# A change to a kernel

A Trainium2 kernel in Tile. Each change is traced through the code before it is run; then its result is given, and at the end why.

## The inputs

The reference program's inputs, by name, type and shape:

~~~text
L0_attn_hidden_states: float32 [16, 256, 128]
L0_attn_Wq: float32 [128, 128]
L0_attn_Wk: float32 [128, 128]
L0_attn_Wv: float32 [128, 128]
L0_attn_conv_q: float32 [128, 4]
L0_attn_conv_k: float32 [128, 4]
L0_attn_conv_v: float32 [128, 4]
L0_attn_Wb: float32 [4, 128]
L0_attn_Wmix: float32 [4, 128]
L0_attn_norm_w: float32 [32]
L0_attn_Wo: float32 [128, 128]
L0_ffn_Wq: float32 [128, 128]
L0_ffn_bq: float32 [128]
L0_ffn_Wk: float32 [128, 128]
L0_ffn_bk: float32 [128]
L0_ffn_Wv: float32 [128, 128]
L0_ffn_bv: float32 [128]
L0_ffn_Wo: float32 [128, 128]
L0_ffn_bo: float32 [128]
L0_ffn_gW: float32 [128, 8]
L0_ffn_gb: float32 [8]
L0_ffn_W1: float32 [8, 128, 256]
L0_ffn_b1: float32 [8, 256]
L0_ffn_W2: float32 [8, 256, 128]
L0_ffn_b2: float32 [8, 128]
L0_ffn_ln1_g: float32 [128]
L0_ffn_ln1_b: float32 [128]
L0_ffn_ln2_g: float32 [128]
L0_ffn_ln2_b: float32 [128]
L1_attn_w_in: float32 [128, 512]
L1_attn_conv_w: float32 [256, 1, 4]
L1_attn_conv_b: float32 [256]
L1_attn_w_B: float32 [256, 16]
L1_attn_w_C: float32 [16, 256]
L1_attn_w_out: float32 [256, 128]
L1_ffn_Wg: float32 [8, 128]
L1_ffn_W1: float32 [8, 256, 128]
L1_ffn_W2: float32 [8, 128, 256]
L1_ffn_W3: float32 [8, 256, 128]
L2_attn_w1: float32 [128, 128]
L2_attn_w2: float32 [128, 128]
L2_attn_v: float32 [128, 1]
L2_ffn_centroids: float32 [8, 128]
L2_ffn_ln_g: float32 [128]
L2_ffn_ln_b: float32 [128]
L2_ffn_w1: float32 [8, 128, 512]
L2_ffn_b1: float32 [8, 512]
L2_ffn_w2: float32 [8, 512, 128]
L2_ffn_b2: float32 [8, 128]
L3_attn_pos_embed: float32 [4, 256, 128]
L3_attn_W_Q: float32 [16, 128, 64]
L3_attn_b_Q: float32 [16, 64]
L3_attn_W_K: float32 [16, 128, 64]
L3_attn_b_K: float32 [16, 64]
L3_attn_W_V: float32 [16, 128, 64]
L3_attn_b_V: float32 [16, 64]
L3_attn_W_O: float32 [16, 64, 128]
L3_attn_b_O: float32 [128]
L3_ffn_gate_w: float32 [6, 128]
L3_ffn_gate_b: float32 [6]
L3_ffn_ew1: float32 [6, 128, 128]
L3_ffn_ew2: float32 [6, 128, 128]
L3_ffn_ew3: float32 [6, 128, 128]
L3_ffn_fc1: float32 [128, 128]
L3_ffn_fc2: float32 [128, 128]
L3_ffn_fc3: float32 [128, 128]
~~~

## The kernel

This version passes the check below. Parts that the changes do not touch are left out, as marked.

~~~python
from contextlib import ExitStack, contextmanager
import numpy as np
import concourse.bass as bass
import concourse.tile as tile
from concourse import mybir
from concourse.ap import dram_disjoint_views
FP = mybir.dt.float32
FR = mybir.dt.float32r
HP = mybir.dt.float16
I32 = mybir.dt.int32
AF = mybir.ActivationFunctionType
ALU = mybir.AluOpType
# ... lines 13 to 17 left out
NTL = NT // P
# ... lines 19 to 22 left out
def _consts():
# ... lines 24 to 34 left out
    c["utri"] = np.triu(np.ones((P, P), np.float32), 1)
# ... lines 36 to 122 left out
class Ctx:
    pass
def rsqrt(K, pool, x, n, eps, scale=1.0, tag="rs"):
# ... lines 126 to 138 left out
def load(K, pool, name, shape=None, eng=None, tag=None):
# ... lines 140 to 147 left out
def load_split(K, pool, name, scale=WS, cols=None):
# ... lines 149 to 159 left out
def split(K, pool, t, name, scale=WS, out=None):
# ... lines 161 to 167 left out
def mm3(K, out, l, r, start=True, stop=True, place=False):
# ... lines 169 to 176 left out
def bank(K, lane=None):
    K.turn += 1
    if lane is None:
        lane = K.lane[K.turn % len(K.lane)]
    return K.ps.tile([P, 512], FP, name=f"ps{lane}", bufs=K.banks[lane])
@contextmanager
def lane(K, *lanes):
    old, K.lane = K.lane, lanes
    yield
    K.lane = old
def lanes(K, es, *n):
    K.ps = es.enter_context(K.tc.tile_pool(name=f"psum{K.turn}", bufs=1, space=PSUM))
    K.banks, K.lane = n, (0, 1)
# ... lines 190 to 212 left out
def x_normal(K, out, x, ln, blk, eng=0):
# ... lines 214 to 220 left out
def ln_rows(K, wk, x, g, b, tag, eng=None):
# ... lines 222 to 227 left out
def transposed_parts(K, pool, x, tag, bufs=None, place=False):
    nc = K.nc
    n = x.shape[1]
    ps = bank(K)[:, : 128 * n]
# ... lines 232 to 248 left out
class Dispatch:
    def __init__(self, K, es, E, name):
        nc = K.nc
        self.K, self.E = K, E
# ... lines 253 to 258 left out
        self.run = p.tile([P, E], FP, name=name + "_run")
        nc.gpsimd.memset(self.run, 0.0)
        self.pos = p.tile([P, NTL, 2], I32, name=name + "_pos")
        self.w = p.tile([P, NTL, 2], FP, name=name + "_w")
        self.ex = p.tile([P, 2, NTL], FP, name=name + "_e")
# ... lines 264 to 268 left out
    def scatter(self, rows, idx):
        self.K.nc.gpsimd.indirect_dma_start(
            out=self.views[self.nv], out_offset=bass.IndirectOffsetOnAxis(ap=idx, axis=0), in_=rows, in_offset=None
# ... lines 272 to 274 left out
        K, wk = self.K, self.wk
# ... lines 276 to 290 left out
    def place(self, blk, sel, rows):
        K, wk, E = self.K, self.wk, self.E
# ... lines 293 to 295 left out
        ps = bank(K)
        n = 4 * E
        bf = both.rearrange("p j e -> p (j e)")
        nc.tensor.matmul(ps[:, 0:n], K.utri, bf, start=True, stop=True)
# ... lines 300 to 303 left out
        nc.vector.tensor_tensor(base[:, 0], self.run, self.ecap, ALU.add)
        for j in range(4):
            nc.vector.tensor_tensor(base[:, j + 1], base[:, j], tot[:, j], ALU.add)
        nc.vector.tensor_tensor(self.run, base[:, 4], self.ecap, ALU.subtract)
# ... lines 308 to 313 left out
        nc.vector.tensor_reduce(self.ex[:, :, js], pf, AX.X, ALU.add)
# ... lines 315 to 321 left out
    def table(self, wk):
        K, E = self.K, self.E
        nc = K.nc
        tf = wk.tile([P, E, 2], FP, name="tailf")
        nc.vector.tensor_tensor(
            tf, self.etail.rearrange("p (e h) -> p e h", h=2), self.run.unsqueeze(2).to_broadcast([P, E, 2]), ALU.add
# ... lines 328 to 336 left out
        nc.vector.tensor_scalar(ni, self.run, 255.0, None, ALU.add)
# ... lines 338 to 366 left out
        exf = self.ex.rearrange("p s j -> p (s j)").unsqueeze(2).to_broadcast([P, n, E])
# ... lines 368 to 385 left out
        K = self.K
# ... lines 387 to 401 left out
class Delta:
# ... lines 403 to 405 left out
        self.K = K
# ... lines 407 to 439 left out
    def prepare(self, half, xn, G):
        K, wk = self.K, self.wk
# ... lines 442 to 448 left out
        for i in range(3):
# ... lines 450 to 460 left out
            yield
        kT, vT = acts[1:]
        ps = bank(K)
        mm3(K, ps, self.bm, parts(xn))
        th = wk.tile([P, 512], FP, name="thb")
        nc.scalar.activation(th, ps, AF.Tanh, scale=0.5 / WS)
# ... lines 467 to 470 left out
        yield
# ... lines 472 to 481 left out
        yield
# ... lines 483 to 486 left out
        yield
        for b in range(2):
# ... lines 489 to 499 left out
            yield
# ... lines 501 to 506 left out
            yield
# ... lines 508 to 512 left out
            yield
    def solve(self, G):
        K, wk = self.K, self.wk
# ... lines 516 to 518 left out
        for j in range(1, 31):
# ... lines 520 to 525 left out
            if j % 2 == 0:
                yield
        nc.vector.transpose(G.AT, A)
    def product(self, blocks, eng, rhs):
        K = self.K
        d = self.bd()
        bd_expand(K, eng, d, blocks)
        ps = bank(K).rearrange("p (n c) -> p n c", c=64)
# ... lines 534 to 536 left out
    def finish1(self, G, F):
        K, wk = self.K, self.wk
# ... lines 539 to 545 left out
        ps = self.product(G.AT[:, :, cs].rearrange("p i n -> p n i"), nc.scalar, vk)
        F.uw = wk.tile([P, 8, 2, 32], FP, name="uw", bufs=2)
        nc.scalar.activation(F.uw.rearrange("p n a i -> p (n a i)"), ps.rearrange("p n c -> p (n c)"), AF.Copy)
        yield
    def finish2(self, G, F):
        K, wk = self.K, self.wk
        nc = K.nc
        ps = self.product(F.kH, nc.vector, F.uw)
# ... lines 554 to 561 left out
        yield
    def finish3(self, G, F):
        K, wk = self.K, self.wk
        nc = K.nc
        ps = self.product(F.QK, nc.scalar, F.uw)
# ... lines 567 to 574 left out
        yield
# ... lines 576 to 578 left out
        for n in range(1, 7):
# ... lines 580 to 582 left out
            yield
        ps = bank(K, 5)[:, :224].rearrange("p (n v) -> p n v", n=7)
# ... lines 585 to 587 left out
        yield
    def finish5(self, G, F):
        K, wk = self.K, self.wk
# ... lines 591 to 596 left out
        yield
# ... lines 598 to 605 left out
        yield
    def finish6(self, G, F):
        K, wk = self.K, self.wk
        nc = K.nc
        oT = F.oT
        ps = bank(K, 5)
# ... lines 612 to 616 left out
        yield
    def begin(self, G, XNT):
        K, wk = self.K, self.wk
# ... lines 620 to 622 left out
        for half in range(2):
# ... lines 624 to 627 left out
            yield from self.prepare(half, xn, G)
        yield from self.solve(G)
    def finish(self, G):
        F = [Ctx() for _ in range(4)]
# ... lines 632 to 634 left out
        for t in range(4 + len(stages) - 1):
            for i in reversed(range(len(stages))):
                if 0 <= t - i < 4:
                    yield from stages[i](G, F[t - i])
    def run(self, XNT):
        G = [Ctx() for _ in range(4)]
        for g in range(4):
            G[g].g = g
            yield from self.begin(G[g], XNT)
            if g:
                yield from self.finish(G[g - 1])
        yield from self.finish(G[3])
def in_place(K, i):
    if K.mark:
        K.tc.add_manual_dep(i.ins, K.mark, K.after, reason="keeps its place beside other work")
class Beside:
    def __init__(self, K, pieces, lane):
        self.K, self.pieces, self.lane, self.n, self.done = K, pieces, lane, 0, False
    def until(self, n):
        while self.n < n and not self.done:
            with lane(self.K, self.lane):
                self.done = next(self.pieces, self) is self
            self.n += 1
class Attn0:
    def __init__(self, K, es, vec):
        nc = K.nc
        self.K = K
# ... lines 662 to 700 left out
    def project(self, C, blk, side):
        K, wk = self.K, self.wk
        nc = K.nc
        ps = bank(K)
        mm3(K, ps, (self.q, self.k)[side], parts(C.xn))
# ... lines 706 to 713 left out
    def queries(self, C, blk):
        K = self.K
        C.q = self.wk.tile([P, 4, 512], HP, name="stk")
        for r in range(4):
            K.nc.sync.dma_start(C.q[32 * r : 32 * r + 32], self.stacks(blk, 0)[:, :, r, :])
    def values(self, b, xn):
        K = self.K
# ... lines 721 to 733 left out
    def step(self, n, ev, at, Q, z):
        K, wk = self.K, self.wk
        nc = K.nc
        b, half = n // 2 % 2, n % 2
        S = Ctx()
# ... lines 739 to 762 left out
        def exps(g, r):
# ... lines 764 to 769 left out
            K.mark = nc.scalar.activation(pt, ps, AF.Exp, scale=1.0 / (WS * WS)).ins.name
# ... lines 771 to 807 left out
        K, wk = self.K, self.wk
# ... lines 809 to 816 left out
    def run(self, enter, first, done, beside):
        K, wk = self.K, self.wk
        plan = []
        def ev(t, f, on=1):
            plan.append((t, len(plan), f, on))
        for blk in range(NB):
            C = Ctx()
            C.z = {}
            def start(C=C, blk=blk):
                C.xn, C.xr = first(blk)
            t0 = 32 * blk
            ev(12 * blk - 25, lambda blk=blk: enter(blk))
            ev(t0 - 22, start)
            for side in (1, 0):
                ev(t0 - 20 - side, lambda C=C, blk=blk, side=side: self.project(C, blk, side))
            ev(t0 - 14, lambda C=C, blk=blk: self.queries(C, blk))
            for b in range(2):
                def vals(C=C, b=b):
                    self.values(b, C.xn)
                    C.z[b] = wk.tile([P, 2, P], FP, name="z")
                ev(t0 + 16 * b + 4.2, vals)
                for half in range(2):
                    self.step(4 * blk + 2 * b + half, ev, t0 + 16 * b + 8 * half, lambda C=C: C.q, lambda C=C, b=b: C.z[b])
                ev(t0 + 16 * b + 22, lambda C=C, b=b: self.out(b, C.z[b], C.xr))
            ev(t0 + 40, lambda C=C, blk=blk: done(blk, C.xr), 4)
        for t, _, f, on in sorted(plan, key=lambda e: e[:2]):
            beside(t)
            with lane(K, on):
                f()
    def gates(self, blk, dsp, x1, keep):
        K, wk = self.K, self.wk
# ... lines 848 to 885 left out
def l0_experts(K, es, dsp, dr):
# ... lines 887 to 893 left out
    T = [Ctx() for _ in range(MT)]
    n = dr.n
    def enter(t):
        dr.until(n + 4 * t)
        T[t].xt = transposed_parts(K, wk, dsp.tile(wk, t), "ext")
    def hidden(t):
# ... lines 900 to 907 left out
        for f in range(2):
            K.mark = nc.scalar.activation(
                hT[:, f, :], hp[:, 256 * f : 256 * f + 256], AF.Relu, bias=b1[:, bass.ds(ea + f, 1)], scale=1.0 / WS
            ).ins.name
# ... lines 912 to 926 left out
def layer0(K, stages):
    nc, tc = K.nc, K.tc
    xd = K.ap["x"]
    XNT = K.nc.dram_tensor("xnt0_d", [NB, P, 1024], HP, kind="Internal").ap()
# ... lines 931 to 933 left out
    with ExitStack() as es:
# ... lines 935 to 943 left out
        with lane(K, 0):
            with ExitStack() as ea:
# ... lines 946 to 964 left out
                dr = Beside(K, dl.run(XNT), 3)
                if "nodelta" in stages:
                    dr.done = True
                at.run(enter, first, done, lambda t: dr.until((t - 10) * 0.9))
            with ExitStack() as ee, lane(K, 0, 1):
# ... lines 970 to 972 left out
        with lane(K, 0):
            for blk in range(NB):
                rows = K.X[:, 4 * blk : 4 * blk + 4, :]
                nc.sync.dma_start(rows, blk_rows(KD, blk))
                dr.until(dr.n + 12)
# ... lines 978 to 980 left out
        dr.until(10000)
# ... lines 982 to 1003 left out
def onehot_slots(K, wk, lo, hi, name="oh"):
# ... lines 1005 to 1011 left out
def l1_route(K, st, wk, XNT, mx):
# ... lines 1013 to 1015 left out
    ps = bank(K)
# ... lines 1017 to 1022 left out
    ps = bank(K)
# ... lines 1024 to 1044 left out
    def search(v, first, rounds, tag):
        base = st.tile([P, 1], FP, name=tag)
        nc.vector.memset(base, first)
        for r in reversed(range(rounds)):
# ... lines 1049 to 1062 left out
            K.mark = nc.tensor.matmul(ps[:, 0:4], same, cv, start=True, stop=True).ins.name
            mx.until(mx.n + 1)
# ... lines 1065 to 1084 left out
    ps = bank(K)
# ... lines 1086 to 1091 left out
    ps = bank(K)
# ... lines 1093 to 1096 left out
    M = st.tile([P, E], FP, name="maxp")
# ... lines 1098 to 1103 left out
    C, _, _ = prefix(K, st, wk, eq, E, "pe")
    nc.vector.tensor_tensor(C, C, bc(R[:, 1]), ALU.is_le)
    nc.vector.tensor_tensor(C, C, eq, ALU.mult)
    nc.vector.tensor_tensor(sel, sel, C, ALU.add)
    C, lo, hi = prefix(K, st, wk, sel, E, "ps")
    idx = st.tile([P, E, 4], I32, name="idx1")
    slots(K, st, wk, C, lo, hi, E, idx, "s1")
    return idx, M
def prefix(K, st, wk, x, E, tag):
    nc = K.nc
    C = st.tile([P, E, 32], FP, name=tag + "C")
    nc.vector.tensor_tensor_scan(
        C.rearrange("p e w -> p (e w)"), K.carry[:, 0 : 32 * E], x.rearrange("p e w -> p (e w)"), 0.0, ALU.mult, ALU.add
    )
    t16 = wk.tile([P, E], HP, name=tag + "t")
    nc.vector.tensor_copy(t16, C[:, :, 31])
    ps = bank(K)
    nc.tensor.matmul(ps[:, 0:E], K.utri, t16, start=True, stop=True)
    lo = st.tile([P, E], FP, name=tag + "lo")
    nc.vector.tensor_copy(lo, ps[:, 0:E])
    nc.vector.tensor_tensor(C, C, lo.unsqueeze(2).to_broadcast([P, E, 32]), ALU.add)
    hi = st.tile([P, E], FP, name=tag + "hi")
    nc.vector.tensor_copy(hi, C[:, :, 31])
    return C, lo, hi
def slots(K, st, wk, C, lo, hi, E, idx, tag):
    nc = K.nc
    R = st.tile([P, E, 33], HP, name=tag + "R")
    nc.vector.tensor_copy(R[:, :, 0:32], C)
    nc.vector.tensor_copy(R[:, :, 32:33], K.pix.unsqueeze(1).to_broadcast([P, E, 1]))
    for e0 in range(0, E, 2):
        ps = bank(K)
# ... lines 1135 to 1146 left out
        nc.vector.scalar_tensor_tensor(idx[:, es], cw[:, :, :, 32], 32.0, n, ALU.mult, ALU.add)
def l1_mixer(K, wp, wk, XNT, S):
# ... lines 1149 to 1176 left out
    yield
    H = []
    for half in range(2):
        xcs = []
        for c in range(4):
            blk = 2 * c + half
            xc = wk.tile([P, 2, 512], FP, name="xc", bufs=4)
            for ch in range(2):
# ... lines 1185 to 1193 left out
                yield
# ... lines 1195 to 1205 left out
    for blk in range(NB):
        c, half = blk // 2, blk % 2
        yz = wk.tile([P, 2, 512], FP, name="yz")
        for ch in range(2):
# ... lines 1210 to 1214 left out
            yield
# ... lines 1216 to 1225 left out
    yield
def l1_experts(K, wp, wk, idx, M, XND, YD, mx):
# ... lines 1228 to 1234 left out
    for e in range(8):
        G = wk.tile([P, 4, D], FP, name="G", bufs=3)
        for t in range(4):
            nc.gpsimd.indirect_dma_start(out=G[:, t, :], out_offset=None, in_=XND, in_offset=bass.IndirectOffsetOnAxis(ap=idx[:, e, t : t + 1], axis=0))
# ... lines 1239 to 1242 left out
        ex = wk.tile([P, 4], FP, name="ex")
        zs = wk.tile([P, 1], FP, name="zs")
        nc.scalar.activation(ex, sp[:, 0:32].rearrange("p (t e) -> p t e", e=8)[:, :, e], AF.Exp, bias=nM[:, e : e + 1], scale=1.0 / WS, accum_out=zs)
# ... lines 1246 to 1249 left out
        nc.vector.tensor_scalar(ex, ex, rz, None, ALU.mult)
        hT = wk.tile([P, 2, 512], FP, name="hT1")
        for f in range(2):
# ... lines 1253 to 1257 left out
            K.mark = nc.scalar.activation(th, h1, AF.Tanh, scale=0.5 / WS).ins.name
            nc.vector.scalar_tensor_tensor(th, th, 1.0, h1, ALU.add, ALU.mult)
            nc.vector.tensor_tensor(hT[:, f], th, h3, ALU.mult)
            mx.until(mx.n + 1)
# ... lines 1262 to 1264 left out
        for t in range(4):
# ... lines 1266 to 1268 left out
            nc.vector.tensor_scalar(y[:, t], yp[:, s], ex[:, t : t + 1], None, ALU.mult)
            i = nc.gpsimd.indirect_dma_start(
                out=YD[t], out_offset=bass.IndirectOffsetOnAxis(ap=idx[:, e, t : t + 1], axis=0), in_=y[:, t, :], in_offset=None, compute_op=ALU.add
            )
            for o in last:
                K.tc.add_manual_dep(i.ins, o, K.after, reason="adds to the same rows in turn")
            new.append(i.ins.name)
        last = new
def layer1(K, stages):
# ... lines 1278 to 1280 left out
    with ExitStack() as es:
# ... lines 1282 to 1285 left out
        nc.gpsimd.memset(z, 0.0)
        for b in range(NB):
            nc.sync.dma_start(rows_of(YB[512 * b : 512 * b + 512, :]), z.rearrange("p (j d) -> p j d", d=D))
        YD = dram_disjoint_views(YB, 4)
        XNT = st.tile([P, 2, NT], HP, name="XNT1")
        S = nc.dram_tensor("s1_d", [NT, D], FP, kind="Internal").ap()
        for blk in range(NB):
            xb = K.X[:, 4 * blk : 4 * blk + 4, :]
            if blk % 4 == 0:
                ln = x_stats(K, wk, blk)
            xn = wk.tile([P, 4, D], FP, name="xn1")
            x_normal(K, xn, xb, ln, blk, 1)
            nc.sync.dma_start(rows_of(XND[512 * blk : 512 * blk + 512, :]), xn)
            ps = bank(K)
            for j in range(4):
                nc.tensor.transpose(ps[:, 128 * j : 128 * j + 128], xn[:, j, :], K.ident)
            s = slice(512 * blk, 512 * blk + 512)
            nc.scalar.activation(XNT[:, 0, s], ps, AF.Copy)
            nc.vector.tensor_tensor(XNT[:, 1, s], ps, XNT[:, 0, s], ALU.subtract)
        mx = Beside(K, l1_mixer(K, st, wk, XNT, S), 1)
        mx.done = "g1" in stages
        mx.until(6)
        if "s1" not in stages:
            with lane(K, 0):
                idx, M = l1_route(K, st, wk, XNT, mx)
            with lane(K, 0, 2):
                l1_experts(K, st, wk, idx, M, XND, YD, mx)
        mx.until(1000)
        K.mark = None
        for blk in range(NB):
            rows = K.X[:, 4 * blk : 4 * blk + 4, :]
            sb = wk.tile([P, 4, D], FP, name="sb1")
            if "g1" not in stages:
                nc.sync.dma_start(sb, rows_of(S[512 * blk : 512 * blk + 512, :]))
            if "s1" in stages:
                nc.vector.tensor_copy(rows, sb)
                continue
            g = wk.tile([P, 4, D], FP, name="g1", bufs=3)
            nc.sync.dma_start(g, rows_of(YB[512 * blk : 512 * blk + 512, :]))
            silu_half(K, wk, g, g)
            if "g1" in stages:
                nc.vector.tensor_copy(rows, g)
                continue
            nc.vector.tensor_tensor(g, g, sb, ALU.mult)
            nc.gpsimd.tensor_tensor(rows, rows, g, ALU.add)
class Balanced:
    def __init__(self, K, st, wk, S):
        nc = K.nc
        self.K, self.st, self.wk = K, st, wk
        self.dig = load_row(K, st, "dig4", 60)
        self.full = st.tile([P, 32], FP, name="c512")
        nc.gpsimd.memset(self.full, 512.0)
        si = S.bitcast(I32)
        key = st.tile([P, 8, 32], I32, name="key2")
        nc.vector.tensor_scalar(key, si, 31, -(1 << 31), ALU.arith_shift_right, ALU.bitwise_or)
        nc.vector.tensor_tensor(key, key, si, ALU.bitwise_xor)
        h = st.tile([P, 8, 32], I32, name="half2")
        self.hi = st.tile([P, 8, 32], FP, name="hi2")
        self.lo = st.tile([P, 8, 32], FP, name="lo2")
        nc.vector.tensor_scalar(h, key, 16, None, ALU.logical_shift_right)
        nc.vector.tensor_copy(self.hi, h)
        nc.vector.tensor_scalar(key, key, 0xFFFF, None, ALU.bitwise_and)
        nc.vector.tensor_copy(self.lo, key)
    def search(self, v, first, tag, beside):
        K, wk = self.K, self.wk
        nc = K.nc
        base = wk.tile([P, 1], FP, name=tag)
        nc.vector.memset(base, first)
        for r in range(4):
            ge = wk.tile([P, 15, 32], HP, name="ge")
            nc.vector.scalar_tensor_tensor(
                ge,
                v.unsqueeze(1).to_broadcast([P, 15, 32]),
                base,
                self.dig[:, 15 * r : 15 * r + 15].unsqueeze(2).to_broadcast([P, 15, 32]),
                ALU.subtract,
                ALU.is_ge,
            )
            ps = bank(K)[:, 0:120]
            gv = ge.rearrange("p n (a b) -> p a n b", a=4)
# ... lines 1366 to 1372 stand in the diff
            nc.vector.tensor_scalar(cnt, cnt, 511.5, None, ALU.is_ge, ALU.add, accum_out=dg)
            nc.vector.scalar_tensor_tensor(base, dg, 16.0 ** (3 - r), base, ALU.mult, ALU.add)
        return base
    def take(self, e, idx, beside):
        K, wk = self.K, self.wk
        nc = K.nc
        hi, lo = self.hi[:, e], self.lo[:, e]
        sel = wk.tile([P, 1, 32], FP, name="sel2")
        s = sel[:, 0]
        if e == 7:
            nc.vector.tensor_scalar(s, hi, 0.0, None, ALU.is_ge)
        else:
            H = self.search(hi, 0.0, "bh", beside)
            v = wk.tile([P, 32], FP, name="v2")
            t = wk.tile([P, 32], FP, name="t2")
            nc.vector.tensor_scalar(t, hi, H, None, ALU.is_equal)
            nc.vector.scalar_tensor_tensor(v, lo, 1.0, t, ALU.add, ALU.mult)
            nc.vector.tensor_scalar(t, hi, H, 70000.0, ALU.is_gt, ALU.mult)
            nc.vector.tensor_tensor(v, v, t, ALU.add)
            L = self.search(v, 1.0, "bl", beside)
            eq = wk.tile([P, 32], FP, name="eq2")
            n = wk.tile([P, 2], HP, name="n2")
            C = wk.tile([P, 32], FP, name="C2")
            nf = wk.tile([P, 1], FP, name="nf2")
            nc.vector.tensor_scalar(eq, v, L, None, ALU.is_equal)
            nc.vector.tensor_scalar(s, v, L, None, ALU.is_gt, ALU.add, accum_out=nf)
            nc.vector.tensor_copy(n[:, 0:1], nf)
            nc.vector.tensor_tensor_scan(C, K.carry[:, 0:32], eq, 0.0, ALU.mult, ALU.add)
# ... lines 1401 to 1407 stand in the diff
            nc.vector.tensor_tensor(C, C, eq, ALU.mult)
            nc.vector.tensor_tensor(s, s, C, ALU.add)
            rest = self.hi[:, e + 1 :]
            nc.vector.scalar_tensor_tensor(rest, sel.to_broadcast([P, 7 - e, 32]), -1e6, rest, ALU.mult, ALU.add)
        C, lo, hi = prefix(K, wk, wk, sel, 1, "p2")
        slots(K, wk, wk, C, lo, hi, 1, idx, "s2")
class Local:
    def __init__(self, K, es, XN, XNT, S):
        nc = K.nc
        self.K, self.XN, self.XNT, self.S = K, XN, XNT, S
        wp = es.enter_context(K.tc.tile_pool(name="l2a", bufs=1))
        self.wk = es.enter_context(K.tc.tile_pool(name="l2aw", bufs=2))
        self.w = load_split(K, wp, "l2_w12")
        self.v = load(K, wp, "l2_v")
        self.band = load(K, wp, "band")
        self.sel = load(K, wp, "sel16")
        self.pq = []
        for i in range(2):
            p = wp.tile([P, 2, 272], FP, name=f"PT{i}")
            q = wp.tile([P, 2, 288], FP, name=f"QT{i}")
            nc.gpsimd.memset(p[:, :, 0:7], 0.0)
            nc.gpsimd.memset(p[:, :, 263:], 0.0)
            nc.gpsimd.memset(q[:, :, 0:15], 0.0)
            nc.gpsimd.memset(q[:, :, 271:], 0.0)
            self.pq.append((p, q))
    def project(self, blk, B):
        K = self.K
        B.pq = p, q = self.pq[blk % 2]
        xt = parts(self.XNT, slice(512 * blk, 512 * blk + 512))
        for i, dst in enumerate((q[:, :, 15:271], p[:, :, 7:263])):
            ps = bank(K)
            mm3(K, ps, cut(self.w, slice(128 * i, 128 * i + 128)), xt, place=True)
            K.nc.scalar.activation(dst, ps.rearrange("p (b t) -> p b t", b=2), AF.Copy, scale=1.0 / WS)
        yield
    def run(self):
        B = [Ctx() for _ in range(NB)]
        for t in range(NB + 2):
            todo = [f(t - i, B[t - i]) for i, f in ((2, self.mix), (1, self.scores), (0, self.project)) if 0 <= t - i < NB]
            while todo:
                for g in list(todo):
                    if next(g, self) is self:
                        todo.remove(g)
                    else:
                        yield
    def scores(self, blk, B):
        K, wk = self.K, self.wk
        nc = K.nc
        PT, QT = B.pq
        ss = bank(K)
        for b in range(2):
            p = PT[:, b].rearrange("p (k m) -> p m k", m=16).unsqueeze(3).to_broadcast([P, 16, 17, 16])
            q = QT[:, b]
            win = bass.AP(tensor=q.tensor, offset=q.offset, ap=[q.ap[0], [1, 16], [16, 17], [1, 16]])
            for h in range(2):
                A = wk.tile([P, 8, 17, 16], FP, name="A2", bufs=3)
                ms = slice(8 * h, 8 * h + 8)
                nc.gpsimd.tensor_tensor(A, p[:, ms], win[:, ms], ALU.add)
                nc.scalar.activation(A, A, AF.Tanh)
                Af = A.rearrange("p m k i -> p m (k i)")
                for i in range(2):
                    for c in range(4):
                        m = 8 * h + 2 * c + i
                        o = nc.tensor.matmul(
                            ss[32 * c : 32 * c + 32, 256 * b : 256 * b + 256],
                            self.v[:, 2 * h + i],
                            Af[:, m - 8 * h, 15 - m : 271 - m],
                            start=(h == 0 and i == 0),
                            stop=(h == 1 and i == 1),
                            tile_position=(0, 32 * c),
                        )
                        in_place(K, o)
                yield
        B.sc = wk.tile([P, 512], FP, name="sc2")
        nc.scalar.activation(B.sc, ss, AF.Copy)
    def mix(self, blk, B):
        K, wk = self.K, self.wk
        nc = K.nc
        sc = B.sc
        ps = bank(K)
        for j in range(4):
# ... lines 1488 to 1497 left out
        yield
        ps = bank(K)
# ... lines 1500 to 1503 left out
        yield
        ws = bank(K)
        in_place(K, nc.tensor.matmul(ws, self.sel, wT, start=True, stop=True))
        op = bank(K)
        for b in range(2):
            bd = wk.tile([P, 2, 256], FP, name="bd2")
            nc.vector.tensor_tensor(
                bd, ws[:, 256 * b : 256 * b + 256].unsqueeze(1).to_broadcast([P, 2, 256]), self.band.rearrange("p (i t) -> p i t", i=2), ALU.mult
            )
            for t in range(2):
                j = 2 * b + t
                for i in range(2):
                    o = nc.tensor.matmul(
                        op[:, 128 * j : 128 * j + 128], bd[:, i, 128 * t : 128 * t + 128], self.XN[:, 4 * blk + 2 * b + i], start=(i == 0), stop=(i == 1)
                    )
                    in_place(K, o)
            yield
        o = wk.tile([P, 4, D], FP, name="o2")
        nc.vector.tensor_tensor(o, op.rearrange("p (j d) -> p j d", j=4), rz.unsqueeze(2).to_broadcast([P, 4, D]), ALU.mult)
        nc.sync.dma_start(rows_of(self.S[512 * blk : 512 * blk + 512, :]), o)
class Experts2:
    def __init__(self, K, es, ND, gb, gW):
        nc = K.nc
        self.K, self.ND = K, ND
        wp = es.enter_context(K.tc.tile_pool(name="l2e", bufs=1))
        self.wk = es.enter_context(K.tc.tile_pool(name="l2ew", bufs=2))
        self.w1 = tuple(wp.tile([P, 4096], HP, name="l2_w1" + n) for n in ("_hi", "_lo"))
        self.b1 = load(K, wp, "l2_b1")
        ps = bank(K)
        for c in range(8):
            s = slice(512 * c, 512 * c + 512)
            t = K.wtmp.tile([P, 512], FP, name="wtmp")
            nc.sync.dma_start(t, K.ap["l2_w1"][:, s])
            for f in range(4):
                nc.tensor.matmul(ps[:, 4 * c + f : 4 * c + f + 1], t[:, 128 * f : 128 * f + 128], gb[:, 1:2], start=True, stop=True)
            split(K, None, t, None, gW, cut(self.w1, s))
        nc.vector.tensor_tensor(self.b1, self.b1, ps[:, 0:32], ALU.add)
        self.w2 = load(K, wp, "l2_w2")
        self.b2 = load_row(K, wp, "l2_b2", 8 * D)
        nc.gpsimd.tensor_scalar(self.b2, self.b2, 0.5, None, ALU.mult)
        self.YD = nc.dram_tensor("y2_d", [NT, D], FP, kind="Internal").ap()
        self.views = dram_disjoint_views(self.YD, 32)
    def run(self, e, idx):
        K, wk = self.K, self.wk
        nc = K.nc
        G = wk.tile([P, 4, D], FP, name="G2")
        for t in range(4):
            nc.gpsimd.indirect_dma_start(out=G[:, t, :], out_offset=None, in_=self.ND, in_offset=bass.IndirectOffsetOnAxis(ap=idx[:, 0, t : t + 1], axis=0))
        xt = transposed_parts(K, wk, G, "xgt2", place=True)
        yield
        hT = [wk.tile([P, 512], FP, name="hT2", bufs=5) for _ in range(4)]
        for f in range(4):
            hp = bank(K)
            c = 512 * e + 128 * f
            mm3(K, hp, cut(self.w1, slice(c, c + 128)), parts(xt), place=True)
            b1 = self.b1[:, 4 * e + f : 4 * e + f + 1]
            nc.scalar.activation(hT[f], hp, AF.Gelu_apprx_tanh, bias=b1, scale=1.0 / WS)
            yield
        yp = bank(K)
        y = wk.tile([P, 4, D], FP, name="y2")
        for t in range(4):
            s = slice(128 * t, 128 * t + 128)
            for f in range(4):
                in_place(K, nc.tensor.matmul(yp[:, s], hT[f][:, s], self.w2[:, (4 * e + f) * D : (4 * e + f + 1) * D], start=(f == 0), stop=(f == 3)))
            yield
        nc.vector.scalar_tensor_tensor(
            y, yp.rearrange("p (t d) -> p t d", t=4), 0.5, self.b2[:, e * D : (e + 1) * D].unsqueeze(1).to_broadcast([P, 4, D]), ALU.mult, ALU.add
        )
        for t in range(4):
            nc.gpsimd.indirect_dma_start(
                out=self.views[4 * e + t], out_offset=bass.IndirectOffsetOnAxis(ap=idx[:, 0, t : t + 1], axis=0), in_=y[:, t, :], in_offset=None
            )
        yield
def layer2(K, stages):
    nc, tc = K.nc, K.tc
    ND = nc.dram_tensor("nrm2_d", [NT, D], FP, kind="Internal").ap()
    RD = nc.dram_tensor("r2_d", [NTL, P], FP, kind="Internal").ap()
    with ExitStack() as es:
        lanes(K, es, 2, 3, 3)
        st = es.enter_context(tc.tile_pool(name="l2st", bufs=1))
        wk = es.enter_context(tc.tile_pool(name="l2wk", bufs=2))
        XN = st.tile([P, NTL, D], FP, name="XN2")
        XNT = st.tile([P, 2, NT], HP, name="XNT2")
        S = nc.dram_tensor("s2_d", [NT, D], FP, kind="Internal").ap()
# ... lines 1588 to 1593 stand in the diff
            xb = K.X[:, js, :]
            if blk % 4 == 0:
                r, m, mv = x_stats(K, wk, blk)
                v = wk.tile([P, 16], FP, name="lxw")
                nc.vector.tensor_tensor(v, mv[:, :, 1], r, ALU.mult)
                nc.vector.tensor_tensor(v, v, r, ALU.mult)
                r2 = rsqrt(K, wk, v, 16, 1e-5, tag="ly")
                nc.vector.tensor_copy(R2[:, 4 * blk : 4 * blk + 16], r2)
                rr, mm = (wk.tile([P, 16], FP, name="lx" + n) for n in "ab")
                nc.vector.tensor_tensor(rr, r, r2, ALU.mult)
                nc.vector.tensor_tensor(mm, m, r2, ALU.mult)
            xn = XN[:, js, :]
            x_normal(K, xn, xb, (r, m), blk, 1)
            nm = wk.tile([P, 4, D], FP, name="nm2")
            x_normal(K, nm, xb, (rr, mm), blk, 1)
            nc.sync.dma_start(rows_of(ND[512 * blk : 512 * blk + 512, :]), nm)
            ps = bank(K)
            for j in range(4):
                nc.tensor.transpose(ps[:, 128 * j : 128 * j + 128], xn[:, j, :], K.ident)
            s = slice(512 * blk, 512 * blk + 512)
            nc.scalar.activation(XNT[:, 0, s], ps, AF.Copy)
            nc.vector.tensor_tensor(XNT[:, 1, s], ps, XNT[:, 0, s], ALU.subtract)
        ps = bank(K)[0:NTL, 0:P]
        nc.tensor.transpose(ps, R2, K.ident)
        rT = st.tile([NTL, P], FP, name="R2T")
        nc.scalar.activation(rT, ps, AF.Copy)
        nc.sync.dma_start(RD, rT)
        rw = st.tile([P, 32], FP, name="R2W")
        nc.sync.dma_start(rw, RD.rearrange("j (a w) -> (j a) w", w=32))
        cf = load(K, st, "l2_cen")
        cen = split(K, st, cf, "cen2", gW)
        ps = bank(K)
        nc.tensor.matmul(ps[:, 256:264], gb[:, 1:2].to_broadcast([P, P]), cf, start=True, stop=True)
        cb = st.tile([P, 8], FP, name="cenb")
        nc.scalar.activation(cb, ps[:, 256:264], AF.Copy, scale=WS)
        for w in range(32):
            mm3(K, ps[:, 8 * w : 8 * w + 8], (XNT[:, 0, w::32], XNT[:, 1, w::32]), cen)
        S8 = st.tile([P, 8, 32], FP, name="s82")
        nc.vector.tensor_tensor(S8, ps[:, 0:256].rearrange("p (w e) -> p e w", e=8), rw.unsqueeze(1).to_broadcast([P, 8, 32]), ALU.mult)
        nc.vector.tensor_tensor(S8, S8, cb.unsqueeze(2).to_broadcast([P, 8, 32]), ALU.add)
        at = Local(K, es, XN, XNT, S)
# ... lines 1635 to 1654 stand in the diff
        for blk in range(NB):
            js = slice(4 * blk, 4 * blk + 4)
            rows = K.X[:, js, :]
            sb = wk.tile([P, 4, D], FP, name="sb2")
            if "g2" not in stages:
                nc.sync.dma_start(sb, rows_of(S[512 * blk : 512 * blk + 512, :]))
            if "s2" in stages:
                nc.vector.tensor_copy(rows, sb)
                continue
            g = wk.tile([P, 4, D], FP, name="g2")
            nc.sync.dma_start(g, rows_of(ex.YD[512 * blk : 512 * blk + 512, :]))
            nc.vector.scalar_tensor_tensor(g, XN[:, js], 0.5, g, ALU.mult, ALU.add)
            silu_half(K, wk, g, g)
            if "g2" in stages:
                nc.vector.tensor_copy(rows, g)
                continue
            nc.vector.tensor_tensor(g, g, sb, ALU.mult)
            nc.gpsimd.tensor_tensor(rows, rows, g, ALU.add)
class Heads:
    def __init__(self, K, es, SD):
        nc = K.nc
        self.K, self.SD = K, SD
        wp = es.enter_context(K.tc.tile_pool(name="l3a", bufs=1))
        self.wk = es.enter_context(K.tc.tile_pool(name="l3aw", bufs=2))
        self.wq, self.wk_, self.wv = (load_split(K, wp, "l3_w" + n) for n in "qkv")
        self.b = load(K, wp, "l3_bqk")
        nc.gpsimd.tensor_scalar(self.b, self.b, WS, None, ALU.mult)
        bv = load(K, wp, "l3_bv")
        self.wo = load(K, wp, "l3_wo")
        bo = load_row(K, wp, "l3_bo", D)
        ps = bank(K)
        for c in range(8):
            nc.tensor.matmul(ps[:, 0:D], bv[:, c : c + 1].to_broadcast([P, P]), self.wo[:, c * D : (c + 1) * D], start=(c == 0), stop=(c == 7))
        self.bo = wp.tile([P, D], FP, name="l3_bo_t")
        nc.vector.tensor_tensor(self.bo, ps[:, 0:D], bo, ALU.add)
        up = load(K, wp, "up")
        self.up = wp.tile([P, P], HP, name="up16")
        nc.gpsimd.tensor_copy(self.up, up)
        self.big = wp.tile([P, P], HP, name="big16")
        nc.gpsimd.tensor_scalar(self.big, K.ident, 60000.0, None, ALU.mult)
        sp = load(K, wp, "spread")
        self.spread = wp.tile([P, 2, P], HP, name="spread16")
        nc.gpsimd.tensor_copy(self.spread.rearrange("p i q -> p (i q)"), sp)
        self.kpad = []
        for i in range(4):
            t = wp.tile([P, 2, 2, 2, 256], HP, name=f"kp{i}")
            nc.gpsimd.memset(t, 0.0)
            self.kpad.append(t)
        self.rz = []
        for i in range(3):
            t = wp.tile([P, 2, P], FP, name=f"rz3_{i}")
            nc.gpsimd.memset(t, 0.0)
            self.rz.append(t)
        self.n = 0
    def keys(self, c, xn):
        K, wk = self.K, self.wk
        nc = K.nc
        s = slice(128 * c, 128 * c + 128)
        q, k = (wk.tile([P, 2, 512], HP, name=n + "3", bufs=4 if n == "q" else 2) for n in "qk")
        for t, w, b in ((q, self.wq, self.b[:, c : c + 1]), (k, self.wk_, self.b[:, 8 + c : 9 + c])):
            ps = bank(K)
            mm3(K, ps, cut(w, s), parts(xn))
            nc.scalar.activation(t[:, 0], ps, AF.Identity, bias=b)
            nc.vector.scalar_tensor_tensor(t[:, 1], ps, b, t[:, 0], ALU.add, ALU.subtract)
        kp = self.kpad[self.n % 4]
        self.n += 1
        for h in range(2):
            r = slice(64 * h, 64 * h + 64)
            nc.sync.dma_start(kp[r, :, h].rearrange("p a b t -> p a (b t)"), k[r])
        return q, kp
    def values(self, xn, b):
        K, wk = self.K, self.wk
        V = wk.tile([P, 2, 1024], FP, name="V3")
        for kt in range(2):
            s = slice(256 * b + 128 * kt, 256 * b + 128 * kt + 128)
            for i in range(2):
                ps = bank(K)
                mm3(K, ps, parts(xn, s), cut(self.wv, slice(512 * i, 512 * i + 512)))
                K.nc.scalar.activation(V[:, kt, 512 * i : 512 * i + 512], ps, AF.Copy, scale=1.0 / WS)
        return V
    def scores(self, q, kp, b, rz, i):
        K, wk = self.K, self.wk
        nc = K.nc
        s1, s0 = bank(K), bank(K)
        for qt, ps in ((1, s1), (0, s0)):
# ... lines 1740 to 1748 left out
        for qt, ps, o in ((1, s1, 0), (0, s0, 512)):
# ... lines 1750 to 1758 left out
        K, wk = self.K, self.wk
# ... lines 1760 to 1773 left out
        K, wk = self.K, self.wk
# ... lines 1775 to 1805 left out
        K, wk = self.K, self.wk
# ... lines 1807 to 1814 left out
    def run(self, XNT):
        K = self.K
        groups = [(blk, g, b) for blk in range(NB) for g in range(4) for b in range(2)]
        qk, V, Z, todo = {}, {}, {}, []
        for n, (blk, g, b) in enumerate(groups):
            if b == 0:
                for bb, gg in ((blk, g), divmod(4 * blk + g + 1, 4)):
                    if (bb, gg) not in qk and bb < NB:
                        qk[bb, gg] = [self.keys(2 * gg + i, XNT[:, bb]) for i in range(2)]
            if g == 0:
                V[b] = self.values(XNT[:, blk], b)
                Z[b] = self.wk.tile([P, 8, 256], FP, name="Z3")
            rz = self.rz[n % 3]
            pts = []
            for i in range(2):
                E = self.scores(*qk[blk, g][i], b, rz, i)
                for f in todo:
                    f()
                todo = [lambda E=E, pts=pts: pts.append(self.turned(E))]
            last = lambda g=g, V=V[b], pts=pts, rz=rz, Z=Z[b]: self.mix(g, V, pts, rz, Z)
            todo.append(last)
            if g == 3:
                todo.append(lambda t=512 * blk + 256 * b, Z=Z[b]: self.out(t, Z))
        for f in todo:
            f()
# ... lines 1840 to 1850 left out
        self.K, self.dsp, self.ZD = K, dsp, ZD
# ... lines 1852 to 1862 left out
        K, wk, dsp = self.K, self.wk, self.dsp
# ... lines 1864 to 1886 left out
        K, wk = self.K, self.wk
# ... lines 1888 to 1900 left out
        K, wk, dsp = self.K, self.wk, self.dsp
# ... lines 1902 to 1919 left out
def layer3(K, stages):
    nc, tc = K.nc, K.tc
    SD = nc.dram_tensor("s3_d", [NT, D], FP, kind="Internal").ap()
    with ExitStack() as es:
# ... lines 1924 to 1926 left out
        XNT = st.tile([P, NB, 2, 512], HP, name="XNT3")
        ZD = nc.dram_tensor("z3_d", [NT, D], FP, kind="Internal").ap()
        dsp = Dispatch(K, es, 6, "mo3")
        ex = Experts3(K, es, dsp, ZD)
        at = Heads(K, es, SD)
        with lane(K, 0):
            for blk in range(NB):
# ... lines 1934 to 1942 left out
                if "s3" not in stages:
                    ex.gates(blk, xn, XNT[:, blk])
                    ex.shared(blk, XNT[:, blk])
            if "s3" not in stages:
                ex.experts()
        if "g3" not in stages:
            with lane(K, 1):
                at.run(XNT)
# ... lines 1951 to 1968 left out
def program(tc, nc, stages=(), **ap):
    K = Ctx()
    K.tc, K.nc, K.ap = tc, nc, ap
    with ExitStack() as es:
        cst = es.enter_context(tc.tile_pool(name="cst", bufs=1))
        K.turn = 0
        K.mark = None
        K.after = mybir.DependencyInfo(mybir.DependencyClass.Sync, mybir.DependencyReason.DATA)
        K.wtmp = es.enter_context(tc.tile_pool(name="wtmp", bufs=2))
        def open_x():
            K.X = es.enter_context(tc.tile_pool(name="xp", bufs=1, side="right")).tile([P, NTL, D], FP, name="X")
        K.open_x = open_x
        K.ident = load(K, cst, "ident")
        K.iota = load(K, cst, "iota")
        K.mtix = load(K, cst, "mtix")
        u = load(K, cst, "utri")
        K.utri = cst.tile([P, P], HP, name="utri16")
        nc.gpsimd.tensor_copy(K.utri, u)
        K.ones16 = cst.tile([P, P], HP, name="ones16")
        nc.gpsimd.memset(K.ones16, 1.0)
        K.ones32 = cst.tile([P, P], FP, name="ones32")
        nc.gpsimd.memset(K.ones32, 1.0)
        K.slot16 = cst.tile([P, 512], HP, name="slot16")
# ... lines 1992 to 1994 left out
        K.slotp = load(K, cst, "slotp")
        K.pix = load(K, cst, "pix")
        K.carry = cst.tile([P, 256], FP, name="carry")
# ... lines 1998 to 2012 left out
def kernel(**inputs):
    import concourse.bacc as bacc
    from concourse.bass_utils import run_bass_kernel_spmd
# ... lines 2016 to 2023 left out
~~~

## The check

Each version is built for the chip and then run in the instruction-level simulator with its race detector on. The run must end, and the outputs must be finite and agree with the reference within bounds. A version can fail by a data race, a semaphore race, a deadlock, NaN or inf, wrong values, a read of memory that it has not written, or a refusal by the build. The simulator fills memory that was never written with NaN and refuses most reads of bytes that still belong to an earlier tile. Tile gives a tile its slot at its first write; tiles of one tag take their slots in the order in which the code first writes them, while other ready work may be reordered; a deadlock over slots is found when the kernel is built.

## Change 1, to the kernel above

~~~diff
--- before.py
+++ after.py
@@ -1366,7 +1366,8 @@
             for a in range(4):
                 i = nc.tensor.matmul(ps, K.ones16, gv[:, a], start=(a == 0), stop=(a == 3))
             K.mark = i.ins.name
-            beside()
+            if r or tag == "bh":
+                beside()
             cnt = wk.tile([P, 15], FP, name="cnt2")
             nc.vector.tensor_reduce(cnt, ps.rearrange("p (n b) -> p n b", b=8), AX.X, ALU.add)
             dg = wk.tile([P, 1], FP, name="dg2")
@@ -1401,7 +1402,8 @@
             nc.vector.tensor_copy(n[:, 1:2], C[:, 31:32])
             ps = bank(K)
             nc.tensor.matmul(ps[:, 0:1], K.ones16, n[:, 0:1], start=True, stop=False)
-            nc.tensor.matmul(ps[:, 0:1], K.utri, n[:, 1:2], start=False, stop=True)
+            K.mark = nc.tensor.matmul(ps[:, 0:1], K.utri, n[:, 1:2], start=False, stop=True).ins.name
+            beside()
             q = wk.tile([P, 1], FP, name="q2")
             nc.vector.tensor_copy(q, ps[:, 0:1])
             nc.vector.scalar_tensor_tensor(C, C, q, self.full, ALU.add, ALU.is_le)
@@ -1588,6 +1590,7 @@
         gb = load(K, st, "l2_gb")
         gW = st.tile([P, 1], FP, name="gW2")
         nc.gpsimd.tensor_scalar(gW, gb[:, 0:1], WS, None, ALU.mult)
+        K.lane = 0, 2
         R2 = st.tile([P, NTL], FP, name="R2")
         for blk in range(NB):
             js = slice(4 * blk, 4 * blk + 4)
@@ -1635,20 +1638,25 @@
         ex = Experts2(K, es, ND, gb, gW)
         da = Beside(K, at.run(), 1)
         da.done = "g2" in stages
+        PRE, RA, RX = 10, 1.2, 1.3
+        da.until(PRE)
         if "s2" not in stages:
             with lane(K, 0):
                 bal = Balanced(K, st, wk, S8)
                 idx = [st.tile([P, 1, 4], I32, name=f"idx2_{e}") for e in range(8)]
-                dx = None
+                def run():
+                    for e in range(8):
+                        yield from ex.run(e, idx[e])
+                dx = Beside(K, run(), 2)
+                C = Ctx()
+                C.n, C.e = 0, 0
                 def beside():
-                    da.until(da.n + 1)
-                    if dx:
-                        dx.until(dx.n + 1)
+                    C.n += 1
+                    da.until(PRE + RA * C.n)
+                    dx.until(min(11 * C.e, RX * (C.n - 8)))
                 for e in range(8):
                     bal.take(e, idx[e], beside)
-                    if dx:
-                        dx.until(100)
-                    dx = Beside(K, ex.run(e, idx[e]), 2)
+                    C.e = e + 1
                 dx.until(100)
         da.until(1000)
         K.mark = None
~~~

### Trace

1. The diff, in order.
 - `Balanced.search`: `beside()` is skipped when `r == 0` and `tag == "bl"`. No buffer changes.
 - `Balanced.take`: the second tie matmul on `ps[:, 0:1]` becomes `K.mark`, and `beside()` is called after it.
 - `layer2`: `K.lane = 0, 2` is set before the block loop, so later `bank(K)` calls use tags `ps0` (2 banks) and `ps2` (3 banks).
 - `layer2` driver: `da.until(10)` runs first. The eight expert generators become one chained generator behind one `Beside` on lane 2, and its count is limited by `min(11 * C.e, RX * (C.n - 8))`. Among the tiles touched are `idx2_0..7`, `G2`, `xgt2`, `hT2`, `y2` and the l2a/l2aw tiles.

2. How many times does one `take` call `beside`? For e below 7, `search(hi, 0.0, "bh", ...)` calls at r = 0, 1, 2, 3, which is 4. `search(v, 1.0, "bl", ...)` calls at r = 1, 2, 3, which is 3. The tie matmul adds 1. The total is 8, so `C.n` runs 1..8 in take(0), 9..16 in take(1) and 17..24 in take(2). For e = 7 there are none, because the branch is `is_ge` only. The final `C.n` is 56.

3. Lane change. `lanes(K, es, 2, 3, 3)` gives banks 2 + 3 + 3 = 8, all of PSUM, and no tag is added. In the set-up code each `bank(K)` tile is read soon after its matmuls. `ps` for `cen` and `S8` is held with no further `bank` call between its writes and its read at `S8`. In `Experts2.__init__` one bank is held across the loop, and `split` on the visible arguments takes no bank (its body is left out). Inside `take` the lane is 0, while `Beside.until` wraps its pieces in `lane(K, self.lane)`, so the pieces take lanes 1 and 2. This closes at `K.ps.tile(..., name=f"ps{lane}", bufs=K.banks[lane])`.

4. Does the tie `ps` survive `beside()`? It is a `ps0` tile with two slots. The pieces that run during `beside()` allocate only `ps1` and `ps2`, and `nc.vector.tensor_copy(q, ps[:, 0:1])` reads it afterwards. The two matmuls of the group keep `start=True` and then `start=False`, and nothing is placed between them in this bank. By the Trainium skill's PSUM page, bits are cleared per bank and quadrant, so piece matmuls in other banks do not disturb it.

5. `da.until(PRE)` with PRE = 10 comes before any `K.mark` of this layer. Is a stale mark used? `layer1` ends its mixer with `K.mark = None`, and the printed `layer2` set-up sets none, so `in_place` adds no edge. `project`, `scores` and `mix` read `XNT`, `XN`, `l2_w12` and so on, all written earlier in the code. They run in the same generator order as before, only earlier. The later targets are `10 + 1.2 * C.n`, up to 77.2, and `da.until(1000)` drains the rest.

6. How many `next` calls does one expert take? In `Experts2.run` the yields are one after `transposed_parts`, four in `for f in range(4)`, four in `for t in range(4)`, and one after the scatters. That makes 10 yields. A separate `Beside` needs an 11th call, which raises the end of the generator. In the chained `run()`, `yield from ex.run(e, idx[e])` does not stop there: call 11 leaves expert 0 and goes straight into `ex.run(1, idx[1])` up to its first yield. The number 11 in `11 * C.e` is therefore one more than an expert's share of 10.

7. Does the rate term keep call 11 from happening early? Trips by hand:
 - take(0): `C.e = 0`, so `min(0, ...)` is 0 or negative and no call is made.
 - take(1), `C.e = 1`: at `C.n = 9` the limit is min(11, 1.3) = 1.3. The loop `while self.n < n` runs at n = 0 and 1, so two calls are made.
 - `C.n = 12`: limit 5.2, six calls so far. `C.n = 15`: limit 9.1, ten calls so far, all of expert 0.
 - `C.n = 16`: 1.3 * 8 = 10.4, and min(11, 10.4) = 10.4. `self.n` is 10 and 10 < 10.4, so one more call is made, the 11th.

8. Where does that 11th call stand? `C.n = 16` is the eighth `beside()` of take(1), the new one after the tie matmul. The call enters `ex.run(1, idx[1])` and issues `indirect_dma_start(out=G[:, t, :], ..., in_=self.ND, in_offset=...(ap=idx[:, 0, t : t + 1]))` for t = 0..3. Who has written `idx2_1`? `st.tile([P, 1, 4], I32, name=f"idx2_{e}")` only names it. Its only writer is `slots(K, wk, wk, C, lo, hi, 1, idx, "s2")`, through `nc.vector.scalar_tensor_tensor(idx[:, es], ...)`. That is the last line of take(1), after the tie step and `prefix`. The gather is thus issued in code before the first write of its index tile.

9. Could Tile repair the order? Its dependencies come from the access history in code order, and at the gather the history of `idx2_1` holds no write. The later write would be ordered after the read, never before it. `K.mark` edges through `in_place` attach only to piece matmuls and point at the tie matmul, so they do not help.

10. Does it recur? In take(2), `C.e = 2` and `C.n = 24`: 1.3 * 16 = 20.8, below 22, so calls reach 21. Call 21 enters expert 2 with `idx2_2` unwritten. In take(6), `C.n = 56`: 1.3 * 48 = 62.4, below 66, so calls reach 63. Call 61 enters expert 6 while take(6) is still running. The fault is systematic.

11. The remaining places. After take(7) `C.e` is 8 and `dx.until(100)` finishes at call 81. Scatter views `self.views[4 * e + t]` stay distinct, 0..31. The chained generator uses the same tags in the same order, with `hT2` at 5 slots for 4 live tiles. The new closure `run` reads `e` and `idx` inside itself, and its own loop variable `e` is local.

12. Weighing. Everything except the expert limit closes. The gather of expert 1 reads `idx2_1` before any write on every schedule, since the call counts are fixed when the kernel is traced. The natural form is a read of never-written memory, either of the index bytes or as row numbers out of bounds. As the slot is given at first write, the build might instead object or stall on a reader without a slot; that is the lesser chance. Forecast: the version fails, on the read of an unwritten index tile.

Verdict before the run: it reads memory that it has not written, or goes out of bounds (chance of passing: 3 in 100).

### Result

The version read memory that it had not written, or went out of bounds.

~~~text
RuntimeError: Attempt to read data for sbuf tensor idx2_1_15098 (id: 2205) accessed memory that's potentially conflicting with
  - SP_12656 (line 1021, 
~~~

## Trying a fix

Step 8 found this: `idx2_1_15098` (id 2205) is the index tile of that gather. `SP_12656`, from line 1021, is the earlier tile to which those bytes still belong; the message is cut there. A repair must cap calls at the 10 yields of step 6 per finished `take`.

~~~diff
--- before.py
+++ after.py
@@ -1654,5 +1654,5 @@
                     C.n += 1
                     da.until(PRE + RA * C.n)
-                    dx.until(min(11 * C.e, RX * (C.n - 8)))
+                    dx.until(min(10 * C.e, RX * (C.n - 8)))
                 for e in range(8):
                     bal.take(e, idx[e], beside)
~~~

With `10 * C.e`, the chain stops at the last yield of expert `C.e - 1`, after its scatters. Call 11 can come only in take(2), call 61 only after take(6), when the needed index tile is written. The final `dx.until(100)` still reaches call 81. No tile or bank is added. The remaining risk is a fault hidden until now in the early mixer pieces or the changed set-up lanes; that weighs little. Chance of passing: 93 in 100.

The patched version passed the check.

The pass confirms `10 * C.e` and, with it, the change's lanes, early pieces and tie mark as a whole, none of them tested alone; the patched version was not run on a chip. It cures the fault and gives up only calls that entered an expert too early. "must cap calls at the 10 yields" is too strong: a bare `yield` after each `yield from` would make 11 safe.

## Why change 1 failed

The rule comes from the code: an expert's first call needs its index tile written earlier in code order, since Tile's dependencies follow the access history and a later write cannot feed the gather. Before the change, `dx = Beside(K, ex.run(e, idx[e]), 2)` was built only after `bal.take(e, ...)`. A chip would be harmed too (not run): the gather would use stale bytes as row numbers.

The trace in hindsight. Steps 6 to 8 decided it: ten yields per expert against a limit of 11, the 11th call at `C.n` = 16, and `slots` as the only writer of the index tile. The recount agrees: 2, 6, 10 and 11 calls at `C.n` = 9, 12, 15 and 16, and 21 calls at 24. The result settles step 12's doubt: the build gave a program, and the simulator refused the read. Step 3 left the body of `split` open, and the patched version keeps those lines.

To carry over. When separate generators are chained with `yield from` under one call budget, count the yields without the final call that ended each one. Then check at the call that enters the next generator that its inputs are already written in code order.
